# A change to a kernel

A Trainium2 kernel in raw Bass. Each change is traced through the code before it is run; then its result is given, and at the end why.

## The inputs

From the reference program:

~~~python
kernel_name = 'mk_gnn_preln_d1_gnn_r8_b2c915'
_drawn_inputs = setup_inputs
def setup_inputs(seed: int=0):
    np.random.seed(seed)
    _w = jnp.asarray
    def _rec_inputs():
        import jax
        import jax.numpy as jnp
        _gk = jax.random.key(seed)
        x = -0.000202 + 1 * jax.random.normal(jax.random.fold_in(_gk, 1), (6250, 128), jnp.float32)
        src = jax.random.randint(jax.random.fold_in(_gk, 2), (100000,), 0, 6250, jnp.int32)
        dst = jax.random.randint(jax.random.fold_in(_gk, 3), (100000,), 0, 6250, jnp.int32)
        _o = jnp.argsort(dst, stable=True)
        src = src[_o]
        dst = dst[_o]
        edge_attr_128 = 9.41057e-06 + 1 * jax.random.normal(jax.random.fold_in(_gk, 11), (100000, 128), jnp.float32)
        return (x, src, dst, edge_attr_128)
    x, src, dst, edge_attr_128 = _rec_inputs()
    def _L0_gnn_setup():
        import jax, jax.numpy as jnp
        import numpy as np
        ALPHA = 0.2
        N_NODES = 6250
        N_EDGES = 200000
        IN_F = 128
        OUT_F = 128
        key = jax.random.key(seed)
        k1, k2, k3, k4, k5 = jax.random.split(key, 5)
        x = jax.random.normal(k1, (N_NODES, IN_F), dtype=jnp.float32)
        edge = jax.random.randint(k2, (2, N_EDGES), 0, N_NODES, dtype=jnp.int64)
        edge_embed = jax.random.normal(k3, (N_EDGES, OUT_F), dtype=jnp.float32)
        a = jax.random.normal(k4, (OUT_F, IN_F + OUT_F), dtype=jnp.float32) * (1.414 * np.sqrt(2.0 / (OUT_F + IN_F + OUT_F)))
        a_2 = jax.random.normal(k5, (1, OUT_F), dtype=jnp.float32) * (1.414 * np.sqrt(2.0 / (1 + OUT_F)))
        return {'x': x, 'edge': edge, 'edge_embed': edge_embed, 'a': a, 'a_2': a_2}
    _L0_gnn_all = _L0_gnn_setup()
    _L0_gnn_in = {k: v for k, v in _L0_gnn_all.items() if k in ('a', 'a_2')}
    del _L0_gnn_all
    return {'x': x, 'src': src, 'dst': dst, 'edge_attr_128': edge_attr_128, 'L0_gnn_a': _L0_gnn_in['a'], 'L0_gnn_a_2': _L0_gnn_in['a_2']}
def setup_inputs(seed=0):
    import zlib
    import numpy as np
    out = dict(_drawn_inputs(seed))
    spreads = {}
    factors = {}
    for name, (base, spread) in spreads.items():
        noise = np.random.default_rng([zlib.crc32(name.encode()), seed]).standard_normal(out[name].shape)
        drawn = base * np.exp(spread * noise) if base else spread * noise
        out[name] = jnp.asarray(drawn.astype(out[name].dtype))
    for name, factor in factors.items():
        out[name] = (out[name] * factor).astype(out[name].dtype)
    return out
~~~

## The kernel

This version passes the check below. Parts that the changes do not touch are left out, as marked.

~~~python
from contextlib import ExitStack
import numpy as np
import concourse.bass as bass
from concourse import mybir
ALU = mybir.AluOpType
ACT = mybir.ActivationFunctionType
F32 = mybir.dt.float32
BF16 = mybir.dt.bfloat16
I16 = mybir.dt.int16
I32 = mybir.dt.int32
U32 = mybir.dt.uint32
AX_X = mybir.AxisListType.X
ENGINE = mybir.EngineType
P = 128
NODES, EDGES, FEAT = 6250, 100000, 128
EPS = 1e-5
SLOPE = 0.2
TINY = 1e-12
WINDOWS = -(-NODES // P)
BUCKETS = WINDOWS + 1
LAST_ROWS = NODES - (WINDOWS - 1) * P
COLS = EDGES // P
TAIL = EDGES - COLS * P
GT = 8
RG = 7
RT = GT * RG
ROUNDS = -(-(COLS + 1) // RT)
TILES = ROUNDS * RT
GROUPS = ROUNDS * RG
LAST_FULL = COLS - (GROUPS - 1) * GT
CHUNKS = [2, 4, 4, 2, 2]
assert sum(CHUNKS) == ROUNDS and RT >= BUCKETS - 1
FIRST = [sum(CHUNKS[:c]) for c in range(len(CHUNKS))]
STEP_ROUND = [FIRST[c] + c for c in range(len(CHUNKS))]
STEP_ROUNDS = ROUNDS + len(CHUNKS)
STEPS = STEP_ROUNDS * RG
MAXT = max(CHUNKS) * RT
SLOTS = 2 * RG
ROW = FEAT + 4
PROB, SRC = FEAT, FEAT + 1
SPAN = 9
ACT_PAIRS = 4
BB = 10
JUNK = 4
PER_BANK = 3
NO_CHECK = "the table's entries are clamped on chip"
FETCH = 5
AHEAD = 4
BLOCKS = -(-TILES // P)
PLAN = [
    ("count", 0), ("stats",), ("rank", 0), ("nodes",), ("feed", 0, 1), ("feed", 1, 1), ("feed", 2, 12),
    ("count", 1), ("rank", 1), ("feed", 14, 12), ("count", 2), ("feed", 26, 4), ("rank", 2),
    ("feed", 30, 5), ("count", 3), ("rank", 3), ("feed", 35, 7), ("count", 4), ("rank", 4),
    ("pairs", 0, 0, 3, 42, 4), ("pairs", 1, 0, 5, 54, 4), ("pairs", 2, 0, 5, 74, 4),
    ("pairs", 3, 0, 1, 94, 4), ("pairs", 3, 1, 3, 98, 0), ("pairs", 4, 0, 3, 98, 0),
]
def stretches(c, r0, r1):
    cuts = {r0, r1} | {r for r in (CHUNKS[c] - 1, CHUNKS[c]) if r0 < r < r1}
    if c == 0 and r0 == 0:
        cuts.add(1)
    cuts = sorted(cuts)
    return list(zip(cuts, cuts[1:]))
def run_feeds(engine, g0, n, feed_group):
    if n == 1:
        feed_group(g0)
    else:
        with engine.Fori(g0, g0 + n) as g:
            feed_group(g)
def run_pairs(engine, c, r0, r1, g0, per, step, feed_group):
    after = {(j + 1) * RG // per - 1: j for j in range(per)}
    for lo, hi in stretches(c, r0, r1):
        def body(r):
            for k in range(RG):
                step(c, r, k)
                if k in after:
                    feed_group(g0 - per * r0 + per * r + after[k])
        if hi - lo == 1:
            body(lo)
        else:
            with engine.Fori(lo, hi) as r:
                body(r)
def hot_buffer(k):
    return 2 if k == RG - 1 else k % 2
def gnn_kernel(nc, x, src, edge_attr, a, a_2, out):
    ctx = ExitStack()
    with ctx:
        def sb(name, shape, dt):
            return ctx.enter_context(nc.sbuf_tensor(name, shape, dt))
        def sem(name):
            return ctx.enter_context(nc.semaphore(name))
        ordered = nc.dram_tensor("ordered_rows", [TILES * P, ROW], F32, kind="Internal").ap()
        self_part = nc.dram_tensor("self_part", [P, WINDOWS * ROW], F32, kind="Internal").ap()
        places = nc.dram_tensor("places", [TILES, P], BF16, kind="Internal").ap()
        feed = sb("feed", [P, SLOTS * GT * ROW], F32)
        back = sb("back", [P, SLOTS * GT * ROW], F32)
        acc = sb("acc", [P, (BUCKETS + SPAN - 1) * ROW], F32)
        node_id = sb("node_id", [P, BUCKETS * ROW], I16)
        table = sb("table", [65, STEPS * GT], I32)
        hots = sb("hots", [P, 3 * GT, P], F32)
        dist = sb("dist", [P, ACT_PAIRS, P], BF16)
        place_rows = sb("place_rows", [P, RG, GT * P], BF16)
        place_hot = sb("place_hot", [P, GT * P], BF16)
        window = sb("window", [P, GT], F32)
        chosen = sb("chosen", [P, GT, BUCKETS], F32)
        score_parts = sb("score_parts", [P, 3, BUCKETS], BF16)
        score_rest = sb("score_rest", [P, BUCKETS], F32)
        src_row = sb("src_row", [P, TILES], I32)
        src16 = sb("src16", [P, TILES], I16)
        bucket = sb("bucket", [P, TILES], BF16)
        dest = sb("dest", [P, SLOTS * GT], U32)
        junk = sb("junk", [P, JUNK, P], F32)
        edge_w = sb("edge_w", [P, FEAT], F32)
# ... lines 113 to 118 left out
        ones_bf = sb("ones_bf", [P, P], BF16)
        zeros = sb("zeros", [1, PER_BANK * (FEAT + 1)], BF16)
        lane = sb("lane", [P, 1], F32)
        bucket_no = sb("bucket_no", [P, BUCKETS], F32)
# ... lines 123 to 140 left out
        count = half[:, BUCKETS * MAXT:2 * BUCKETS * MAXT]
# ... lines 142 to 154 left out
        psum = ctx.enter_context(nc.psum_tensor("psum", [P, 8 * 512], F32))
        psum_sets = psum[:, 0:6 * 512].rearrange("p (s b f) -> p s b f", s=2, b=3)
        SCORES, RANKS = 6, 7
        def bank(b, lo, n, rows=P):
            return psum[0:rows, b * 512 + lo:b * 512 + lo + n]
        names = """x_loaded a_loaded src_loaded pool_set released landed fed vec hots_done ends_done shift_done picks_done picks_added
# ... lines 161 to 163 left out
            edge_dots place_hot_done window_copied selected zed_done node_scores leaky_done prob_done tagged act_hot dve_hot dist_done
            step_done acc_done scaled_done scaledT_done scaledT_copied out_ready self_added result_done
            final_loaded stored""".split()
        (x_loaded, a_loaded, src_loaded, pool_set, released, landed, fed, vec, hots_done, ends_done, shift_done, picks_done, picks_added,
         started_done, pairs_done, table_done, place_made, placeT_done, placeT_copied, place_stored,
         weights_step, weights_copied, stats_done, mean_done, var_done, std_done, rstd_done, centred_done,
         centredT_done, centredT_copied, self_done, self_copied, self_saved, parts_done, acc_zero,
         edge_dots, place_hot_done, window_copied, selected, zed_done, node_scores, leaky_done, prob_done, tagged, act_hot, dve_hot, dist_done,
         step_done, acc_done, scaled_done, scaledT_done, scaledT_copied, out_ready, self_added, result_done,
         final_loaded, stored) = (sem(n) for n in names)
        load_sem = [sem(f"load{k}") for k in range(RG)]
        place_sem = [sem(f"place{k}") for k in range(RG)]
        scattered = [sem(f"scattered{k}") for k in range(RG)]
        back_sem = [sem(f"back{k}") for k in range(RG)]
        feed_g = feed[:, :].rearrange("p (g r) -> p g r", r=GT * ROW)
        back_g = back[:, :].rearrange("p (g r) -> p g r", r=GT * ROW)
        edge_cols = edge_attr[0:COLS * P, :].rearrange("(p t) f -> p t f", t=COLS)
        ordered_g = ordered.rearrange("(g p u) r -> g p (u r)", p=P, u=GT)
        acc_w = acc[:, :].rearrange("p (w r) -> p w r", r=ROW)
        fin_x = feed[:, WINDOWS * ROW:2 * WINDOWS * ROW].rearrange("p (w r) -> p w r", r=ROW)
        stage = hots[:, 0:RG, :]
        stageT = hots[:, RG:2 * RG, :]
        def x_windows(dst):
            whole = x[0:(WINDOWS - 1) * P, :].rearrange("(w p) f -> p w f", p=P)
            return ((dst[:, 0:WINDOWS - 1, 0:FEAT], whole),
                    (dst[0:LAST_ROWS, WINDOWS - 1, 0:FEAT], x[(WINDOWS - 1) * P:NODES, :]))
        WIN, SLOT, PLACE = 0, 32, 64
        MOST = {WIN: (BUCKETS - 1) * ROW, SLOT: (SLOTS * GT - 1) * ROW, PLACE: 5 * 512 + 2 * (FEAT + 1)}
        def load_pairs(engine, S, what, lo, n):
            got = []
            for at in range(lo, lo + n, 4):
                _, vals = nc.values_load_multi_w_load_instructions(
                    table[what:what + 1, bass.ds(S * GT + at, min(4, lo + n - at))], engines=[engine],
                    min_val=0, max_val=MOST[what], skip_runtime_bounds_check_because=NO_CHECK)
                got += vals
            return got
        def step_no(c, r, k):
            return (STEP_ROUND[c] + r) * RG + k
        def row_tags(slot):
            return feed_g[:, bass.ds(slot, 1), :].rearrange("p g (u r) -> p (g u) r", r=ROW)
        block = ctx.enter_context(nc.Block())
        @block.sync
        def _(sp):
            def load(g, slot, k):
                sp.dma_start(row_tags(slot)[:, :, 0:FEAT], edge_cols[:, bass.ds(g * GT, GT), :])\
                  .then_inc(load_sem[k], 16)
            def load_places(g, k):
                rows = places[bass.ds(g * GT, GT), :].rearrange("(a t) p -> a (t p)", a=1)
                sp.dma_start(place_rows[:, k, :], rows.to_broadcast([P, GT * P])).then_inc(place_sem[k], 16)
# ... lines 213 to 227 left out
            for k in range(AHEAD):
                load_places(k, k)
            def pass_on(r, k, first, last=False):
                g = r * RG + k
                sp.wait_ge(load_sem[k], 16 * (r + 1))
                sp.wait_ge(place_sem[k], 16 * (r + 1))
                sp.sem_inc(landed, 1)
                if last and k + AHEAD >= RG:
                    return
                if not first or k + AHEAD >= RG:
                    sp.wait_ge(leaky_done, g + AHEAD - RG + 1)
                load_places(g + AHEAD, (k + AHEAD) % RG)
# ... lines 240 to 242 left out
            with sp.Fori(1, ROUNDS - 2) as r:
                for k in range(RG):
                    pass_on(r, k, False)
                    sp.wait_ge(scattered[k], 16 * GT * r)
                    load((r + 1) * RG + k, ((r + 1) % 2) * RG + k, k)
            r = ROUNDS - 2
            for k in range(RG):
                pass_on(r, k, False)
                sp.wait_ge(scattered[k], 16 * GT * r)
                slot = ((r + 1) % 2) * RG + k
                if k < RG - 1:
# ... lines 254 to 263 left out
            for k in range(RG):
                sp.wait_ge(scattered[k], 16 * GT * ROUNDS)
            sp.wait_ge(self_saved, 16)
            sp.dma_start(feed[:, 0:WINDOWS * ROW], self_part).then_inc(final_loaded, 16)
            for dst, part in x_windows(fin_x):
                sp.dma_start(dst, part).then_inc(final_loaded, 16)
# ... lines 270 to 277 left out
        def _(pool):
# ... lines 279 to 313 left out
            def scatter_round(r, parity):
                for k in range(RG):
                    slot = parity * RG + k
                    pool.wait_ge(fed, r * RG + k + 1)
                    if not isinstance(r, int) or r > 0:
                        pool.wait_ge(scattered[k], r * (16 * GT))
                    pool.sem_inc(released, 1)
                    for u in range(GT):
                        n = slot * GT + u
                        pool.indirect_dma_start(
                            out=ordered, out_offset=bass.IndirectOffsetOnAxis(ap=dest[:, n:n + 1], axis=0),
                            in_=feed[:, n * ROW:(n + 1) * ROW], in_offset=None,
                        ).then_inc(scattered[k], 16)
            scatter_round(0, 0)
            scatter_round(1, 1)
# ... lines 329 to 332 left out
        def _(act):
# ... lines 334 to 366 left out
            def scale_rows(g):
                tags = row_tags(g % SLOTS)
                act.wait_ge(leaky_done, g + 1)
                act.activation(tags[:, :, PROB], leaky[:, bass.ds(g % 2, 1), :].rearrange("p a t -> p (a t)"),
                               ACT.Exp, scale=-1.0).then_inc(prob_done, 1)
                act.activation(tags[:, :, SRC], src16[:, bass.ds(g * GT, GT)], ACT.Copy).then_inc(tagged, 1)
                act.wait_ge(prob_done, g + 1)
                for u in range(GT):
                    emb = tags[:, u, 0:FEAT]
                    last = act.activation(emb, emb, ACT.Copy, scale=tags[:, u, PROB:PROB + 1])
                last.then_inc(fed, 1)
            def feed_group(g):
                if not isinstance(g, int) or g > 0:
                    scale_rows(g - 1)
                if isinstance(g, int) and g == GROUPS - 1:
                    scale_rows(g)
            def read_back(c, r, k):
                g = (FIRST[c] + r) * RG + k
                act.dma_start(back_g[:, bass.ds(((FIRST[c] + r) % 2) * RG + k, 1), :],
                              ordered_g[bass.ds(g, 1), :, :].rearrange("g p r -> p g r")).then_inc(back_sem[k], 16)
            def start_chunk(c):
                if c == 0:
                    act.wait_ge(table_done, len(CHUNKS))
                    act.wait_ge(pool_set, 24)
                else:
                    act.wait_ge(step_done, STEP_ROUND[c] * RG)
                for q in range(RG):
                    act.wait_ge(scattered[q], 16 * GT * (FIRST[c] + CHUNKS[c]))
                for q in range(FETCH):
                    read_back(c, 0, q)
            def step(c, r, k):
                S, n = step_no(c, r, k), CHUNKS[c]
                slots = load_pairs(ENGINE.Activation, S, SLOT, 0, ACT_PAIRS)
                wins = load_pairs(ENGINE.Activation, S, WIN, 0, ACT_PAIRS)
                later = not isinstance(S, int) or S >= 2
                if later:
                    act.wait_ge(step_done, S - 1)
                ahead = (r, k + FETCH) if k + FETCH < RG else (r + 1, k + FETCH - RG)
                if not isinstance(r, int) or ahead[0] < n:
                    read_back(c, *ahead)
                if not isinstance(r, int) or r < n:
                    act.wait_ge(back_sem[k], 16 * (FIRST[c] + r + 1))
                if not isinstance(S, int) or S > 0:
                    act.wait_ge(act_hot, ACT_PAIRS * S)
                for u in range(ACT_PAIRS):
                    act.activation(dist[:, u, :], node_id[:, bass.ds(wins[u], P)], ACT.Abs, scale=-1.0,
                                   bias=back[:, bass.ds(slots[u] + SRC, 1)]).then_inc(dist_done, 1)
                act.wait_ge(dist_done, ACT_PAIRS * (S + 1))
                for u in range(ACT_PAIRS):
                    act.activation(hots[:, hot_buffer(k) * GT + u, :], dist[:, u, :], ACT.Relu, bias=1.0,
                                   scale=-1.0).then_inc(act_hot, 1)
            for what, *at in PLAN:
                if what == "stats":
                    nodes()
                elif what == "feed":
                    run_feeds(act, *at, feed_group)
                elif what == "pairs":
                    if at[1] == 0:
                        start_chunk(at[0])
                    run_pairs(act, *at, step, feed_group)
            with act.Fori(0, WINDOWS // RG) as i:
                for k in range(RG):
                    act.wait_ge(scaledT_done, RG * i + k + 1)
                    act.copy(stageT[:, k, :], bank(k, 0, P)).then_inc(scaledT_copied, 1)
        @block.tensor
        def _(pe):
# ... lines 433 to 447 left out
            def rank_sums(c):
                pe.wait_ge(ends_done, c + 1)
                pe.matmul(bank(RANKS, 0, BUCKETS), below[:, :], ends[:, 1:BUCKETS + 1], start=True, stop=False)
                pe.matmul(bank(RANKS, 0, BUCKETS), above[:, :], ends[:, 0:BUCKETS], start=False, stop=True)
                pe.matmul(bank(RANKS, 64, 1, BUCKETS), ends[:, 0:BUCKETS], ones_bf[:, 0:1], start=True, stop=True)\
                  .then_inc(shift_done, 1)
            def pick_sums(c, i):
                tiles = CHUNKS[c] * RT
                first = isinstance(i, int) and i == 0
                for k in range(BB):
                    pe.wait_ge(picks_done, c * BUCKETS + i * BB + k + 1)
                    pe.matmul(bank(RANKS, P, tiles), ident[:, :], picked[:, k * tiles:(k + 1) * tiles],
                              start=first and k == 0, stop=k == BB - 1, skip_group_check=True)\
                      .then_inc(picks_added, 1)
            def table_sums(c):
                npairs = CHUNKS[c] * RT + RT
                pe.wait_ge(started_done, c + 1)
                pe.matmul(bank(RANKS, P, npairs, 65), ones_bf[0:BUCKETS, 0:65], started[:, 0:npairs],
                          start=True, stop=True).then_inc(pairs_done, 1)
            def products(i):
                for k in range(RG):
                    pe.wait_ge(centred_done, RG * i + k + 1)
                    pe.transpose(bank(k, 0, P), stage[:, k, :], ident[:, :]).then_inc(centredT_done, 1)
                for k in range(RG):
                    pe.wait_ge(centredT_copied, RG * i + k + 1)
                    pe.matmul(bank(k, P, FEAT + 1), stageT[:, k, :], A1w[:, :], start=True, stop=True)\
                      .then_inc(self_done, 1)
            def look_up(g):
                pe.wait_ge(place_hot_done, g + 1)
                for u in range(GT):
                    for part in range(3):
                        last = pe.matmul(bank(SCORES, u * BUCKETS, BUCKETS), place_hot[:, u * P:(u + 1) * P],
                                         score_parts[:, part, :], start=part == 0, stop=part == 2)
                last.then_inc(node_scores, 1)
            def feed_group(g):
                if not isinstance(g, int) or g < GROUPS - 1:
                    look_up(g + 1)
            def step(c, r, k):
                S = step_no(c, r, k)
                slots = load_pairs(ENGINE.PE, S, SLOT, 0, GT)
                outs = load_pairs(ENGINE.PE, S, PLACE, 0, GT)
                if not isinstance(S, int) or S >= 2:
                    pe.wait_ge(acc_done, S - 1)
                for b in range(3):
                    pe.matmul(psum_sets[:, bass.ds(S % 2, 1), b, 0:PER_BANK * (FEAT + 1)], zeros[:, 0:P], zeros[:, :],
                              start=True, stop=False, skip_group_check=True)
                for u in range(GT):
                    if u == 0:
                        pe.wait_ge(act_hot, ACT_PAIRS * (S + 1))
                    if u == ACT_PAIRS:
                        pe.wait_ge(dve_hot, (GT - ACT_PAIRS) * (S + 1))
                    last = pe.matmul(psum[:, bass.ds(outs[u], FEAT + 1)], hots[:, hot_buffer(k) * GT + u, :],
                                     back[:, bass.ds(slots[u], FEAT + 1)], start=False, stop=u == GT - 1,
                                     skip_group_check=True)
                last.then_inc(step_done, 1)
            for what, *at in PLAN:
                if what == "count":
                    rank_sums(at[0])
                elif what == "rank" and at[0] == 0:
                    pe.wait_ge(weights_copied, 5)
                    products(0)
                    pick_sums(0, 0)
                    with pe.Fori(1, BUCKETS // BB) as i:
                        products(i)
                        pick_sums(0, i)
# ... lines 513 to 524 left out
                elif what == "pairs":
                    run_pairs(pe, *at, step, feed_group)
            pe.wait_ge(acc_done, STEPS)
            with pe.Fori(0, WINDOWS // RG) as i:
                for k in range(RG):
# ... lines 530 to 535 left out
        def _(dve):
            made = [0]
            def done(ins):
                made[0] += 1
                ins.then_inc(vec, 1)
                dve.wait_ge(vec, made[0])
            dve.wait_ge(src_loaded, 32)
            dve.wait_ge(pool_set, 20)
            dve.tensor_copy(src16[:, :], src_row[:, :]).then_inc(vec, 1)
            tmp = picked[:, 0:TILES].bitcast(I32)
            dve.tensor_scalar(tmp, src_row[:, :], 7, None, ALU.arith_shift_right).then_inc(vec, 1)
            dve.wait_ge(vec, 2)
            made[0] = 2
            done(dve.tensor_copy(bucket[:, :], tmp))
# ... lines 550 to 552 left out
            def count_chunk(c):
                t0, tiles = FIRST[c] * RT, CHUNKS[c] * RT
                with dve.Fori(0, BUCKETS // BB) as i:
                    for k in range(BB):
                        dve.tensor_scalar(hot[:, bass.ds((i * BB + k) * tiles, tiles)], bucket[:, t0:t0 + tiles],
                                          bucket_no[:, bass.ds(i * BB + k, 1)], None, ALU.is_equal)\
                           .then_inc(hots_done, 1)
                dve.wait_ge(hots_done, BUCKETS * (c + 1))
                flat = BUCKETS * tiles
                done(dve.tensor_tensor_scan(count[:, 0:flat], hot[:, 0:flat], hot[:, 0:flat], 0.0, ALU.add, ALU.max))
                by_bucket = count[:, 0:flat].rearrange("p (b t) -> p b t", t=tiles)
                dve.tensor_copy(ends[:, 1:BUCKETS + 1], by_bucket[:, :, tiles - 1]).then_inc(ends_done, 1)
            def rank_chunk(c):
                t0, tiles = FIRST[c] * RT, CHUNKS[c] * RT
                dve.wait_ge(shift_done, c + 1)
                done(dve.tensor_scalar(shift[:, :], bank(RANKS, 0, BUCKETS), -1.0, None, ALU.add))
                def pick(i, k, first):
                    at = bass.ds((i * BB + k) * tiles, tiles)
                    n = c * BUCKETS + i * BB + k
                    if not first:
                        dve.wait_ge(picks_added, n - BB + 1)
                    dve.scalar_tensor_tensor(out=picked[:, k * tiles:(k + 1) * tiles], in0=count[:, at],
                                             scalar=shift[:, bass.ds(i * BB + k, 1)], in1=hot[:, at],
                                             op0=ALU.add, op1=ALU.mult).then_inc(picks_done, 1)
                for k in range(BB):
                    pick(0, k, c == 0)
# ... lines 579 to 585 left out
                dve.tensor_scalar(pa, ri, low + mid, low + mid, ALU.arith_shift_right, ALU.logical_shift_left)\
                   .then_inc(vec, 1)
                dve.tensor_scalar(pb, ri, P - 1, mid, ALU.bitwise_and, ALU.logical_shift_left).then_inc(vec, 1)
                dve.tensor_scalar(pc, ri, low, GT - 1, ALU.arith_shift_right, ALU.bitwise_and).then_inc(vec, 1)
                made[0] += 3
                dve.wait_ge(vec, made[0])
                done(dve.tensor_tensor(pa, pa, pb, ALU.bitwise_or))
                done(dve.tensor_tensor(pa, pa, pc, ALU.bitwise_or))
                done(dve.tensor_scalar(src_row[:, t0:t0 + tiles], pa, float(FIRST[c] * RT * P), None, ALU.add))
                npairs = tiles + RT
                fp = first_pair
                done(dve.tensor_copy(first_pair_i[:, :], bank(RANKS, 64, 1, BUCKETS)))
                done(dve.tensor_scalar(first_pair_i[:, :], first_pair_i[:, :], low, None, ALU.arith_shift_right))
                done(dve.tensor_copy(fp[:, 0:1], first_pair_i[:, :]))
                done(dve.tensor_scalar(fp[:, 1:2], fp[:, 0:1], float(tiles - 1), lane[0:BUCKETS, :], ALU.min, ALU.add))
                dve.tensor_scalar(started[:, 0:npairs], pair_no[0:BUCKETS, 0:npairs], fp[:, 1:2], None, ALU.is_ge)\
                   .then_inc(started_done, 1)
                dve.wait_ge(pairs_done, c + 1)
                win, tile, wrap = (v[:, 0:npairs] for v in (row_win, row_tile, row_wrap))
                done(dve.tensor_scalar(win, bank(RANKS, P, npairs, 65), -1.0, None, ALU.add))
                done(dve.tensor_tensor(tile, pair_no[0:65, 0:npairs], win, ALU.subtract))
                done(dve.tensor_scalar(tile, tile, float(tiles - 1), float((FIRST[c] % 2) * RT), ALU.min, ALU.add))
                for _ in range((tiles + RT - 1) // (SLOTS * GT)):
                    done(dve.tensor_scalar(wrap, tile, float(SLOTS * GT), float(-SLOTS * GT), ALU.is_ge, ALU.mult))
                    done(dve.tensor_tensor(tile, tile, wrap, ALU.add))
                s0 = STEP_ROUND[c] * RG
                at = slice(s0 * GT, s0 * GT + npairs)
                dve.tensor_scalar(table[WIN:WIN + 1, at], win[WIN:WIN + 1], float(ROW), None, ALU.mult).then_inc(vec, 1)
                dve.tensor_scalar(table[SLOT:SLOT + 1, at], tile[SLOT:SLOT + 1], float(ROW), None, ALU.mult)\
                   .then_inc(vec, 1)
                made[0] += 2
                dve.wait_ge(vec, made[0])
                dve.wait_ge(pool_set, 22)
                steps = win.rearrange("q (s n) -> q s n", n=GT)
                since = tile.rearrange("q (s n) -> q s n", n=GT)
                done(dve.tensor_tensor(since, steps, steps[:, :, 0:1].to_broadcast([65, npairs // GT, GT]), ALU.subtract))
                wide = FEAT + 1
                done(dve.tensor_scalar(wrap, tile, float(PER_BANK), float(512 - PER_BANK * wide), ALU.is_ge, ALU.mult))
                done(dve.tensor_scalar(win, tile, float(2 * PER_BANK), float(512 - PER_BANK * wide), ALU.is_ge, ALU.mult))
                done(dve.tensor_tensor(wrap, wrap, win, ALU.add))
                done(dve.tensor_tensor(wrap, wrap, psum_set[:, (s0 % 2) * GT:(s0 % 2) * GT + npairs], ALU.add))
                done(dve.scalar_tensor_tensor(out=wrap, in0=tile, scalar=float(wide), in1=wrap, op0=ALU.mult, op1=ALU.add))
                dve.tensor_copy(table[PLACE:PLACE + 1, at], wrap[PLACE:PLACE + 1]).then_inc(table_done, 1)
                dve.wait_ge(table_done, c + 1)
            def node_stats():
                dve.wait_ge(x_loaded, 32)
                dve.wait_ge(pool_set, 23)
                for w in range(WINDOWS):
                    dve.bn_stats(stats[:, w * 6:(w + 1) * 6], acc[:, w * ROW:w * ROW + FEAT]).then_inc(stats_done, 1)
                dve.wait_ge(stats_done, WINDOWS)
                both = stats.rearrange("p (w s) -> p w s", s=6)
                mean, var, half_gap = moments[:, :, 0], moments[:, :, 1], kept[:, :]
                dve.tensor_tensor(mean, both[:, :, 1], both[:, :, 4], ALU.add).then_inc(vec, 1)
                dve.tensor_tensor(half_gap, both[:, :, 1], both[:, :, 4], ALU.subtract).then_inc(vec, 1)
                dve.tensor_tensor(var, both[:, :, 2], both[:, :, 5], ALU.add).then_inc(vec, 1)
                made[0] += 3
                dve.wait_ge(vec, made[0])
                done(dve.tensor_scalar(mean, mean, -0.5, None, ALU.mult))
                done(dve.tensor_scalar(half_gap, half_gap, 0.5, None, ALU.mult))
                done(dve.tensor_tensor(half_gap, half_gap, half_gap, ALU.mult))
                dve.scalar_tensor_tensor(out=var, in0=var, scalar=1.0 / FEAT, in1=half_gap, op0=ALU.mult,
                                         op1=ALU.add).then_inc(var_done, 1)
                dve.wait_ge(std_done, 1)
                dve.reciprocal(rstd[:, :], rstd[:, :]).then_inc(rstd_done, 1)
            def nodes():
                dve.wait_ge(self_copied, WINDOWS)
                full, rest = acc_w[:, 0:WINDOWS, FEAT], score_rest[:, 0:WINDOWS]
                done(dve.tensor_copy(score_parts[:, 0, 0:WINDOWS], full))
                done(dve.tensor_tensor(rest, full, score_parts[:, 0, 0:WINDOWS], ALU.subtract))
                done(dve.tensor_copy(score_parts[:, 1, 0:WINDOWS], rest))
                done(dve.tensor_tensor(rest, rest, score_parts[:, 1, 0:WINDOWS], ALU.subtract))
                dve.tensor_copy(score_parts[:, 2, 0:WINDOWS], rest).then_inc(parts_done, 1)
                dve.wait_ge(parts_done, 1)
                dve.wait_ge(weights_copied, 5)
                start_group(0)
            def start_group(g):
                slot = g % SLOTS
                dve.wait_ge(landed, g + 1)
                dve.tensor_scalar(place_hot[:, :], place_rows[:, bass.ds(g % RG, 1), :].rearrange("p a n -> p (a n)"),
                                  lane[:, :], None, ALU.is_equal).then_inc(place_hot_done, 1)
                dve.tensor_copy(window[:, :], bucket[:, bass.ds(g * GT, GT)]).then_inc(window_copied, 1)
                for u in range(GT):
                    if u == 0 and (not isinstance(g, int) or g > 0):
                        dve.wait_ge(edge_dots, g * GT)
                    if u == JUNK:
                        dve.wait_ge(edge_dots, g * GT + JUNK)
                    dve.scalar_tensor_tensor(out=junk[:, u % JUNK, :],
                                             in0=feed[:, bass.ds((slot * GT + u) * ROW, FEAT)],
                                             scalar=1.0, in1=edge_w[:, :], op0=ALU.mult, op1=ALU.mult,
                                             accum_out=edge_score[:, u:u + 1]).then_inc(edge_dots, 1)
            def end_group(g):
                dve.tensor_copy(dest[:, bass.ds((g % SLOTS) * GT, GT)], src_row[:, bass.ds(g * GT, GT)])
                dve.wait_ge(node_scores, g + 1)
                dve.wait_ge(window_copied, g + 1)
                for u in range(GT):
                    dve.scalar_tensor_tensor(out=chosen[:, u, :], in0=bucket_no[:, :], scalar=window[:, u:u + 1],
                                             in1=bank(SCORES, u * BUCKETS, BUCKETS), op0=ALU.is_equal, op1=ALU.mult,
                                             accum_out=node_part[:, u:u + 1]).then_inc(selected, 1)
                dve.wait_ge(selected, (g + 1) * GT)
                dve.wait_ge(edge_dots, (g + 1) * GT)
                if not isinstance(g, int) or g > 0:
                    dve.wait_ge(leaky_done, g)
                dve.tensor_tensor(zed[:, :], node_part[:, :], edge_score[:, :], ALU.add).then_inc(zed_done, 1)
                dve.wait_ge(zed_done, g + 1)
                if not isinstance(g, int) or g > 1:
                    dve.wait_ge(prob_done, g - 1)
                dve.scalar_tensor_tensor(out=leaky[:, bass.ds(g % 2, 1), :].rearrange("p a t -> p (a t)"),
                                         in0=zed[:, :], scalar=SLOPE, in1=zed[:, :],
                                         op0=ALU.mult, op1=ALU.max).then_inc(leaky_done, 1)
            def feed_group(g):
                end_group(g)
                if not isinstance(g, int) or g < GROUPS - 1:
                    start_group(g + 1)
            def add_step(S):
                first_win, = load_pairs(ENGINE.DVE, S, WIN, 0, 1)
                last_win, = load_pairs(ENGINE.DVE, S, WIN, GT - 1, 1)
                dve.wait_ge(step_done, S + 1)
                if not isinstance(S, int) or S > 0:
                    dve.wait_ge(acc_done, S)
                sums = acc[:, bass.ds(first_win, SPAN * ROW)]\
                    .rearrange("p (b w r) -> p b w r", b=SPAN // PER_BANK, w=PER_BANK)[:, :, :, 0:FEAT + 1]
                new = psum_sets[:, bass.ds(S % 2, 1), :, 0:PER_BANK * (FEAT + 1)]\
                    .rearrange("p s b (w f) -> p (s b) w f", w=PER_BANK)
                with dve.If(last_win - first_win >= PER_BANK * ROW):
                    dve.tensor_tensor(sums[:, 1:], sums[:, 1:], new[:, 1:], ALU.add)
                dve.tensor_tensor(sums[:, 0], sums[:, 0], new[:, 0], ALU.add).then_inc(acc_done, 1)
            def step(c, r, k):
                S = step_no(c, r, k)
                lag = not isinstance(S, int) or S >= 2
                if isinstance(S, int) and S == 0:
                    dve.wait_ge(self_saved, 16)
                    dve.memset(acc[:, :], 0.0).then_inc(acc_zero, 1)
                    dve.wait_ge(acc_zero, 1)
                    dve.wait_ge(pool_set, 24)
                wins = load_pairs(ENGINE.DVE, S, WIN, ACT_PAIRS, GT - ACT_PAIRS)
                slots = load_pairs(ENGINE.DVE, S, SLOT, ACT_PAIRS, GT - ACT_PAIRS)
                if not isinstance(r, int) or r < CHUNKS[c]:
                    dve.wait_ge(back_sem[k], 16 * (FIRST[c] + r + 1))
                if lag:
                    dve.wait_ge(step_done, S - 1)
                for u in range(ACT_PAIRS, GT):
                    dve.tensor_scalar(hots[:, hot_buffer(k) * GT + u, :], node_id[:, bass.ds(wins[u - ACT_PAIRS], P)],
                                      back[:, bass.ds(slots[u - ACT_PAIRS] + SRC, 1)], None, ALU.is_equal)\
                       .then_inc(dve_hot, 1)
                if lag:
                    add_step(S - 2)
            for what, *at in PLAN:
                if what == "count":
                    count_chunk(at[0])
                elif what == "rank":
                    rank_chunk(at[0])
                elif what == "stats":
                    node_stats()
                elif what == "nodes":
                    nodes()
                elif what == "feed":
                    run_feeds(dve, *at, feed_group)
                elif what == "pairs":
                    run_pairs(dve, *at, step, feed_group)
            add_step(STEPS - 2)
            add_step(STEPS - 1)
            dve.wait_ge(acc_done, STEPS)
            total = acc_w[:, 0:WINDOWS, PROB]
            done(dve.tensor_scalar(denom[:, :], total, 0.0, TINY, ALU.is_equal, ALU.mult))
            done(dve.tensor_tensor(denom[:, :], denom[:, :], total, ALU.add))
            done(dve.reciprocal(inv[:, :], denom[:, :]))
            done(dve.tensor_tensor(kept[:, :], total, inv[:, :], ALU.mult))
            dve.wait_ge(final_loaded, 48)
            with dve.Fori(0, WINDOWS // RG) as i:
                for k in range(RG):
                    w = RG * i + k
                    dve.tensor_scalar(stage[:, k, :], acc[:, bass.ds(w * ROW, FEAT)], inv[:, bass.ds(w, 1)], None,
                                      ALU.mult).then_inc(scaled_done, 1)
                for k in range(RG):
                    w = RG * i + k
# ... lines 761 to 770 left out
_INS = [("x", F32), ("src", I32), ("edge_attr_128", F32), ("L0_gnn_a", F32), ("L0_gnn_a_2", F32)]
def kernel(x, src, dst, edge_attr_128, L0_gnn_a, L0_gnn_a_2):
# ... lines 773 to 777 left out
    for name, dt in _INS:
        arr = np.ascontiguousarray(given[name])
        arrays[f"in_{name}"] = arr
        args.append(nc.dram_tensor(f"in_{name}", arr.shape, dt, kind="ExternalInput").ap())
    args.append(nc.dram_tensor("out_0", (NODES, FEAT), F32, kind="ExternalOutput").ap())
# ... lines 783 to 786 left out
~~~

## The check

Each version is built for the chip and then run in the instruction-level simulator with its race detector on. The run must end, and the outputs must be finite and agree with the reference within bounds. A version can fail by a data race, a semaphore race, a deadlock, NaN or inf, wrong values, a read of memory that it has not written, or a refusal by the build. The simulator fills memory that was never written with NaN and refuses most reads of bytes that still belong to an earlier tile.

## Change 1, to the kernel above

~~~diff
--- before.py
+++ after.py
@@ -50,9 +50,9 @@
 PLAN = [
     ("count", 0), ("stats",), ("rank", 0), ("nodes",), ("feed", 0, 1), ("feed", 1, 1), ("feed", 2, 12),
     ("count", 1), ("rank", 1), ("feed", 14, 12), ("count", 2), ("feed", 26, 4), ("rank", 2),
-    ("feed", 30, 5), ("count", 3), ("rank", 3), ("feed", 35, 7), ("count", 4), ("rank", 4),
-    ("pairs", 0, 0, 3, 42, 4), ("pairs", 1, 0, 5, 54, 4), ("pairs", 2, 0, 5, 74, 4),
-    ("pairs", 3, 0, 1, 94, 4), ("pairs", 3, 1, 3, 98, 0), ("pairs", 4, 0, 3, 98, 0),
+    ("feed", 30, 5), ("count", 3), ("rank", 3), ("feed", 35, 7), ("count", 4), ("rank", 4), ("feed", 42, 4),
+    ("pairs", 0, 0, 3, 46, 4), ("pairs", 1, 0, 5, 58, 4), ("pairs", 2, 0, 5, 78, 4),
+    ("pairs", 3, 0, 3, 98, 0), ("pairs", 4, 0, 3, 98, 0),
 ]
 def stretches(c, r0, r1):
     cuts = {r0, r1} | {r for r in (CHUNKS[c] - 1, CHUNKS[c]) if r0 < r < r1}
@@ -79,6 +79,8 @@
         else:
             with engine.Fori(lo, hi) as r:
                 body(r)
+def early(c):
+    return 0 < c < len(CHUNKS) - 1
 def hot_buffer(k):
     return 2 if k == RG - 1 else k % 2
 def gnn_kernel(nc, x, src, edge_attr, a, a_2, out):
@@ -95,7 +97,7 @@
         back = sb("back", [P, SLOTS * GT * ROW], F32)
         acc = sb("acc", [P, (BUCKETS + SPAN - 1) * ROW], F32)
         node_id = sb("node_id", [P, BUCKETS * ROW], I16)
-        table = sb("table", [65, STEPS * GT], I32)
+        table = sb("table", [65, STEPS * GT * 2], I32)
         hots = sb("hots", [P, 3 * GT, P], F32)
         dist = sb("dist", [P, ACT_PAIRS, P], BF16)
         place_rows = sb("place_rows", [P, RG, GT * P], BF16)
@@ -187,16 +189,21 @@
             whole = x[0:(WINDOWS - 1) * P, :].rearrange("(w p) f -> p w f", p=P)
             return ((dst[:, 0:WINDOWS - 1, 0:FEAT], whole),
                     (dst[0:LAST_ROWS, WINDOWS - 1, 0:FEAT], x[(WINDOWS - 1) * P:NODES, :]))
-        WIN, SLOT, PLACE = 0, 32, 64
-        MOST = {WIN: (BUCKETS - 1) * ROW, SLOT: (SLOTS * GT - 1) * ROW, PLACE: 5 * 512 + 2 * (FEAT + 1)}
+        HOT, PRODUCT, ADD = 0, 32, 64
+        LAST_WIN, LAST_SLOT = (BUCKETS - 1) * ROW, (SLOTS * GT - 1) * ROW
+        MOST = {HOT: (LAST_WIN, LAST_SLOT), PRODUCT: (LAST_SLOT, 5 * 512 + (PER_BANK - 1) * (FEAT + 1)),
+                ADD: (LAST_WIN, LAST_WIN)}
         def load_pairs(engine, S, what, lo, n):
             got = []
-            for at in range(lo, lo + n, 4):
+            for at in range(2 * lo, 2 * (lo + n), 8):
                 _, vals = nc.values_load_multi_w_load_instructions(
-                    table[what:what + 1, bass.ds(S * GT + at, min(4, lo + n - at))], engines=[engine],
-                    min_val=0, max_val=MOST[what], skip_runtime_bounds_check_because=NO_CHECK)
+                    table[what:what + 1, bass.ds(S * (2 * GT) + at, min(8, 2 * (lo + n) - at))], engines=[engine],
+                    min_val=0, max_val=max(MOST[what]), skip_runtime_bounds_check_because=NO_CHECK)
                 got += vals
-            return got
+            first, second = (
+                [nc.s_assert_within(v, 0, most, skip_runtime_bounds_check_because=NO_CHECK) for v in got[e::2]]
+                for e, most in enumerate(MOST[what]))
+            return first, second
         def step_no(c, r, k):
             return (STEP_ROUND[c] + r) * RG + k
         def row_tags(slot):
@@ -384,23 +391,30 @@
                 g = (FIRST[c] + r) * RG + k
                 act.dma_start(back_g[:, bass.ds(((FIRST[c] + r) % 2) * RG + k, 1), :],
                               ordered_g[bass.ds(g, 1), :, :].rearrange("g p r -> p g r")).then_inc(back_sem[k], 16)
+            def scattered_chunk(c):
+                for q in range(RG):
+                    act.wait_ge(scattered[q], 16 * GT * (FIRST[c] + CHUNKS[c]))
             def start_chunk(c):
+                if early(c):
+                    return
                 if c == 0:
                     act.wait_ge(table_done, len(CHUNKS))
                     act.wait_ge(pool_set, 24)
                 else:
                     act.wait_ge(step_done, STEP_ROUND[c] * RG)
-                for q in range(RG):
-                    act.wait_ge(scattered[q], 16 * GT * (FIRST[c] + CHUNKS[c]))
+                scattered_chunk(c)
                 for q in range(FETCH):
                     read_back(c, 0, q)
             def step(c, r, k):
                 S, n = step_no(c, r, k), CHUNKS[c]
-                slots = load_pairs(ENGINE.Activation, S, SLOT, 0, ACT_PAIRS)
-                wins = load_pairs(ENGINE.Activation, S, WIN, 0, ACT_PAIRS)
+                wins, slots = load_pairs(ENGINE.Activation, S, HOT, 0, ACT_PAIRS)
                 later = not isinstance(S, int) or S >= 2
                 if later:
                     act.wait_ge(step_done, S - 1)
+                if isinstance(r, int) and r == n and c + 1 < len(CHUNKS) and early(c + 1) and 1 <= k <= FETCH:
+                    if k == 1:
+                        scattered_chunk(c + 1)
+                    read_back(c + 1, 0, k - 1)
                 ahead = (r, k + FETCH) if k + FETCH < RG else (r + 1, k + FETCH - RG)
                 if not isinstance(r, int) or ahead[0] < n:
                     read_back(c, *ahead)
@@ -484,8 +498,7 @@
                     look_up(g + 1)
             def step(c, r, k):
                 S = step_no(c, r, k)
-                slots = load_pairs(ENGINE.PE, S, SLOT, 0, GT)
-                outs = load_pairs(ENGINE.PE, S, PLACE, 0, GT)
+                slots, outs = load_pairs(ENGINE.PE, S, PRODUCT, 0, GT)
                 if not isinstance(S, int) or S >= 2:
                     pe.wait_ge(acc_done, S - 1)
                 for b in range(3):
@@ -609,23 +622,28 @@
                     done(dve.tensor_scalar(wrap, tile, float(SLOTS * GT), float(-SLOTS * GT), ALU.is_ge, ALU.mult))
                     done(dve.tensor_tensor(tile, tile, wrap, ALU.add))
                 s0 = STEP_ROUND[c] * RG
-                at = slice(s0 * GT, s0 * GT + npairs)
-                dve.tensor_scalar(table[WIN:WIN + 1, at], win[WIN:WIN + 1], float(ROW), None, ALU.mult).then_inc(vec, 1)
-                dve.tensor_scalar(table[SLOT:SLOT + 1, at], tile[SLOT:SLOT + 1], float(ROW), None, ALU.mult)\
+                pairs = table[:, s0 * 2 * GT:(s0 * GT + npairs) * 2].rearrange("q (n e) -> q n e", e=2)
+                steps = win.rearrange("q (s n) -> q s n", n=GT)
+                since = tile.rearrange("q (s n) -> q s n", n=GT)
+                adds = pairs[ADD:ADD + 1].rearrange("q (s n) e -> q s n e", n=GT)[:, :, 0, :]
+                row = float(ROW)
+                dve.tensor_scalar(pairs[HOT:HOT + 1, :, 0], win[HOT:HOT + 1], row, None, ALU.mult).then_inc(vec, 1)
+                dve.tensor_scalar(pairs[HOT:HOT + 1, :, 1], tile[HOT:HOT + 1], row, None, ALU.mult).then_inc(vec, 1)
+                dve.tensor_scalar(pairs[PRODUCT:PRODUCT + 1, :, 0], tile[PRODUCT:PRODUCT + 1], row, None, ALU.mult)\
                    .then_inc(vec, 1)
-                made[0] += 2
+                dve.tensor_scalar(adds[:, :, 0], steps[ADD:ADD + 1, :, 0], row, None, ALU.mult).then_inc(vec, 1)
+                made[0] += 4
                 dve.wait_ge(vec, made[0])
                 dve.wait_ge(pool_set, 22)
-                steps = win.rearrange("q (s n) -> q s n", n=GT)
-                since = tile.rearrange("q (s n) -> q s n", n=GT)
                 done(dve.tensor_tensor(since, steps, steps[:, :, 0:1].to_broadcast([65, npairs // GT, GT]), ALU.subtract))
+                done(dve.tensor_scalar(adds[:, :, 1], since[ADD:ADD + 1, :, GT - 1], row, None, ALU.mult))
                 wide = FEAT + 1
                 done(dve.tensor_scalar(wrap, tile, float(PER_BANK), float(512 - PER_BANK * wide), ALU.is_ge, ALU.mult))
                 done(dve.tensor_scalar(win, tile, float(2 * PER_BANK), float(512 - PER_BANK * wide), ALU.is_ge, ALU.mult))
                 done(dve.tensor_tensor(wrap, wrap, win, ALU.add))
                 done(dve.tensor_tensor(wrap, wrap, psum_set[:, (s0 % 2) * GT:(s0 % 2) * GT + npairs], ALU.add))
                 done(dve.scalar_tensor_tensor(out=wrap, in0=tile, scalar=float(wide), in1=wrap, op0=ALU.mult, op1=ALU.add))
-                dve.tensor_copy(table[PLACE:PLACE + 1, at], wrap[PLACE:PLACE + 1]).then_inc(table_done, 1)
+                dve.tensor_copy(pairs[PRODUCT:PRODUCT + 1, :, 1], wrap[PRODUCT:PRODUCT + 1]).then_inc(table_done, 1)
                 dve.wait_ge(table_done, c + 1)
             def node_stats():
                 dve.wait_ge(x_loaded, 32)
@@ -696,18 +714,20 @@
                 end_group(g)
                 if not isinstance(g, int) or g < GROUPS - 1:
                     start_group(g + 1)
-            def add_step(S):
-                first_win, = load_pairs(ENGINE.DVE, S, WIN, 0, 1)
-                last_win, = load_pairs(ENGINE.DVE, S, WIN, GT - 1, 1)
-                dve.wait_ge(step_done, S + 1)
-                if not isinstance(S, int) or S > 0:
-                    dve.wait_ge(acc_done, S)
+            def add_step(S, loaded=None):
+                (first_win,), (others,) = loaded or load_pairs(ENGINE.DVE, S, ADD, 0, 1)
                 sums = acc[:, bass.ds(first_win, SPAN * ROW)]\
                     .rearrange("p (b w r) -> p b w r", b=SPAN // PER_BANK, w=PER_BANK)[:, :, :, 0:FEAT + 1]
                 new = psum_sets[:, bass.ds(S % 2, 1), :, 0:PER_BANK * (FEAT + 1)]\
                     .rearrange("p s b (w f) -> p (s b) w f", w=PER_BANK)
-                with dve.If(last_win - first_win >= PER_BANK * ROW):
+                def wait():
+                    dve.wait_ge(step_done, S + 1)
+                    if not isinstance(S, int) or S > 0:
+                        dve.wait_ge(acc_done, S)
+                with dve.If(others >= PER_BANK * ROW):
+                    wait()
                     dve.tensor_tensor(sums[:, 1:], sums[:, 1:], new[:, 1:], ALU.add)
+                wait()
                 dve.tensor_tensor(sums[:, 0], sums[:, 0], new[:, 0], ALU.add).then_inc(acc_done, 1)
             def step(c, r, k):
                 S = step_no(c, r, k)
@@ -717,18 +737,15 @@
                     dve.memset(acc[:, :], 0.0).then_inc(acc_zero, 1)
                     dve.wait_ge(acc_zero, 1)
                     dve.wait_ge(pool_set, 24)
-                wins = load_pairs(ENGINE.DVE, S, WIN, ACT_PAIRS, GT - ACT_PAIRS)
-                slots = load_pairs(ENGINE.DVE, S, SLOT, ACT_PAIRS, GT - ACT_PAIRS)
+                wins, slots = load_pairs(ENGINE.DVE, S, HOT, ACT_PAIRS, GT - ACT_PAIRS)
+                if lag:
+                    add_step(S - 2, load_pairs(ENGINE.DVE, S - 2, ADD, 0, 1))
                 if not isinstance(r, int) or r < CHUNKS[c]:
                     dve.wait_ge(back_sem[k], 16 * (FIRST[c] + r + 1))
-                if lag:
-                    dve.wait_ge(step_done, S - 1)
                 for u in range(ACT_PAIRS, GT):
                     dve.tensor_scalar(hots[:, hot_buffer(k) * GT + u, :], node_id[:, bass.ds(wins[u - ACT_PAIRS], P)],
                                       back[:, bass.ds(slots[u - ACT_PAIRS] + SRC, 1)], None, ALU.is_equal)\
                        .then_inc(dve_hot, 1)
-                if lag:
-                    add_step(S - 2)
             for what, *at in PLAN:
                 if what == "count":
                     count_chunk(at[0])
~~~

### Trace

1. Hunks in order.
   - PLAN: `("feed", 42, 4)` is added. The pairs feeds shift to 46, 58 and 78, and chunk 3's two entries merge with per=0.
   - `early(c)` is added, true for c = 1, 2, 3.
   - `table` goes from `[65, STEPS * GT]` to twice that many columns.
   - Rows become HOT 0, PRODUCT 32 and ADD 64, holding interleaved pairs. `load_pairs` reads up to 8 values per load and returns two lists.
   - ACT: `scattered_chunk` is added. The first five read-backs of chunks 1..3 move into steps k = 1..5 of the previous chunk's extra round.
   - PE loads PRODUCT.
   - `rank_chunk` writes the interleaved columns.
   - `add_step` takes preloaded values, and its waits move into and after the `If`.
   - The DVE step calls `add_step(S - 2)` before the hot writes and drops its own `step_done` wait.

2. Constants. COLS=781, RT=56, ROUNDS=14, GROUPS=98, BUCKETS=50. FIRST = 0,2,6,10,12. STEP_ROUND = 0,3,8,13,16. STEPS=133. Feeds run 0..41, then 42..45, 46..57 (3x4), 58..77 and 78..97 (5x4), so each group occurs once. Group 97 falls in chunk 2 at r=4, a single-trip stretch, so it is an int and the ACT branch `g == GROUPS - 1` is taken. With per=0, `after` is empty and nothing divides by zero.

3. Can the early wait on `scattered` hang?
   - Chunk 1 needs rounds 0..5, groups 0..41. ACT has already scaled up to 44 before pairs 0.
   - Chunk 2 needs groups up to 69. At c=1, r=4, k=1, `feed_group(74)` has run, so 73 is scaled.
   - Chunk 3 needs up to 83. At c=2, r=4, k=1, 93 is scaled.
   - Pool waits only on `fed` and earlier `scattered` in the printed lines, so these waits are met. Pool also waits for round r-1 of the same k before issuing round r, so increments from different rounds cannot be mistaken for one another.

4. Do early read-backs overwrite live `back` slots?
   - Every FIRST is even, so round 0 of the next chunk uses slots 0..6.
   - The extra round n reads tiles at least 56n+8k-49 and at most 56n-1, all in round n-1, slots 7..13.
   - Slot q of the even half was last read at step (n-1, q). At (n, k), ACT has waited `step_done >= S - 1`, which is past that step, and PE's step follows both `act_hot` and `dve_hot`.
   - For c=0 at k=1, S=15 and the wait is 14, so steps 0..13 are done. This closes.
   - In the next chunk, step (0,2) loads slot 7 after its own S-2, so after all earlier steps.
   - Is `back_sem[q]` still one DMA at a time? ACT waited for the previous value at (n-1, q). Chunk 4 keeps the ordinary start, since `early(4)` is false and the previous extra round skips it. Each read-back is issued once.

5. Table contents. Chunk c covers (CHUNKS+1)*7 steps, 133 in all. HOT gets win and tile columns, PRODUCT gets tile, then the place. ADD gets first win and, from `since[..., GT - 1]`, last minus first. The four `vec` increments match `made[0] += 4`, and the wait stands before `since` overwrites `tile`. ADD entries 1..7 of a step stay unwritten, but `load_pairs(..., ADD, 0, 1)` reads only columns 16S and 16S+1. DVE waited `vec` for both. The writes keep the input's partition, at starts 0, 32 and 64.

6. Bounds. `acc`: 49\*132 + 9\*132 = 58\*132, exactly its width. Slots: 111\*132+129 is under 14784. Places: 2560+258+129 is under 4096. HOT 4..7 reads columns 8..15 of the 16. The build's treatment of eight values in one load is not visible in the printed lines.

7. Does DVE lose protection of `hots`? Buffers by k are 0,1,0,1,0,1,2. Step S reuses S-2 or S-3. `add_step(S - 2)` waits `step_done >= S - 1` outside the `If` as well, before the hot writes. At S=2 it waits for 1, and PE's step 0 needed only hots already made. PE's step S needs `acc_done >= S - 1`, given by that same add. At S=132 the wait is 131. The two adds touch disjoint `acc` rows, and the increment sits on the later one. No race or cycle.

8. Space. Is the doubled `table` affordable? A `[65, N]` tensor takes its bytes on all partitions: 133\*8\*2\*4 = 8512, up 4256. Printed SBUF tensors, bytes per partition:
   - `feed` 59136 + `back` 59136 + `acc` 30624 + `node_id` 13200 = 162096
   - `table` 8512 → 170608; `hots` 12288 → 182896; `dist` 1024 → 183920
   - `place_rows` 14336 → 198256; `place_hot` 2048 → 200304
   - `window` 32, `chosen` 1600, `score_parts` 300, `score_rest` 200 → 202436
   - `src_row` 3136, `src16` 1568, `bucket` 1568, `dest` 448 → 209156
   - `junk` 2048, `edge_w` 512, `ones_bf` 256, `zeros` 774, `lane` 4, `bucket_no` 200 → 212950

   The Trainium skill's SBUF page gives 224 KiB less 16 KiB of descriptor scratch, about 208 KiB, which is 212992. Only 42 bytes remain.

9. Are there undisplayed tensors above 42 bytes? `leaky` (64), `zed`, `edge_score` and `node_part` (32 each) live while feed groups run between steps, when `feed`, `back`, `acc` and `hots` are all live. They could hide there only in padding columns. `ident` is also needed throughout, and as a full matrix takes at least 256 bytes. `A1w` and others come on top. The old version's printed sum was 208694, leaving 4298 for the rest. The change takes 4256 of that and shrinks nothing. The declarations and the construction of `nc` are partly left out, so a smaller scratch cannot be excluded.

10. Weighing. Steps 3 to 7 close the ordering, the values and the bounds. The riskiest new access is the early `read_back(c + 1, 0, k - 1)`, closed by `act.wait_ge(step_done, S - 1)` and `scattered_chunk`. The fault that would be met first, on every schedule, is allocation: with the stated usable size the SBUF total exceeds the limit by at least a few hundred bytes. The forecast is a refusal by the build for lack of space, with doubt only about the reserve actually taken.

Verdict before the run: the build refuses it (chance of passing: 36 in 100).

### Result

The version passed the check.

## Why change 1 passed

A near version deadlocked:

~~~text
DeadlockException: Deadlock detected!
simulate(): machine quiescent with 5 timeline(s) still parked — deadlock:
  Core 0: PL waits for ACT, ACT waits for PL.
  The program has branches, so an instruction said to be still to come may never run.
  Core 0: PL is stuck at I-1267 (EventSemaphore, just before kernel.py:330): fed (Sem106) is 69 and must be >= 70. ACT I-5612 (Activation, kernel.py:383) would add 1, but comes 22 instructions after I-5550, where ACT is stuck; 20 more instructions would add to it.
[cut]
~~~

From that version to this one:

~~~diff
--- before.py
+++ after.py
@@ -51,7 +51,7 @@
     ("count", 0), ("stats",), ("rank", 0), ("nodes",), ("feed", 0, 1), ("feed", 1, 1), ("feed", 2, 12),
     ("count", 1), ("rank", 1), ("feed", 14, 12), ("count", 2), ("feed", 26, 4), ("rank", 2),
-    ("feed", 30, 5), ("count", 3), ("rank", 3), ("feed", 35, 7), ("count", 4), ("rank", 4),
-    ("pairs", 0, 0, 3, 42, 4), ("pairs", 1, 0, 5, 54, 4), ("pairs", 2, 0, 5, 74, 4),
-    ("pairs", 3, 0, 1, 94, 4), ("pairs", 3, 1, 3, 98, 0), ("pairs", 4, 0, 3, 98, 0),
+    ("feed", 30, 5), ("count", 3), ("rank", 3), ("feed", 35, 7), ("count", 4), ("rank", 4), ("feed", 42, 4),
+    ("pairs", 0, 0, 3, 46, 4), ("pairs", 1, 0, 5, 58, 4), ("pairs", 2, 0, 5, 78, 4),
+    ("pairs", 3, 0, 3, 98, 0), ("pairs", 4, 0, 3, 98, 0),
 ]
 def stretches(c, r0, r1):
@@ -412,8 +412,8 @@
                 if later:
                     act.wait_ge(step_done, S - 1)
-                if isinstance(r, int) and r == n and c + 1 < len(CHUNKS) and early(c + 1) and k < FETCH:
-                    if k == 0:
+                if isinstance(r, int) and r == n and c + 1 < len(CHUNKS) and early(c + 1) and 1 <= k <= FETCH:
+                    if k == 1:
                         scattered_chunk(c + 1)
-                    read_back(c + 1, 0, k)
+                    read_back(c + 1, 0, k - 1)
                 ahead = (r, k + FETCH) if k + FETCH < RG else (r + 1, k + FETCH - RG)
                 if not isinstance(r, int) or ahead[0] < n:
~~~

The riskiest point is ACT's early `scattered_chunk(c + 1)`. It needs chunk `c + 1`'s groups scattered; those need `fed`, which ACT itself raises. By the code, every group in it must be scaled earlier in ACT's program order.

Chunk 2 ends at group 69, so Pool needs `fed` at 70. The near version waited at c=1, r=4, k=0. With `("pairs", 1, 0, 5, 54, 4)`, the last `feed_group` before it is 69. That scales 68 and leaves `fed` at 69. Group 69 is scaled by `feed_group(70)`, which follows step k=0. ACT waits for Pool's scatters and Pool for ACT. The message prints that pair: `fed` 69, needing 70, with ACT's increment behind the instruction where it is stuck.

In the passing version, `("pairs", 1, 0, 5, 58, 4)` and `k == 1` put `feed_group(74)` ahead of the wait, so `fed` is 74. Chunk 1 needs 42 and ACT has 45 before pairs begin. Chunk 3 needs 84 and has 94. By the count, either edit alone gives enough: 73 from the plan with k=0, exactly 70 from k=1 with the old plan; neither was run.

The early read-backs do not overwrite rows in use. `act.wait_ge(step_done, S - 1)` puts each after the previous chunk's last read of those slots.

On a chip. No chip run of this version is shown, and a pass in the simulator leaves that open.

The trace in hindsight. Steps 8 to 10 went wrong. The printed sum, 212950 bytes, recounts correctly. Step 8 then took "about 208 KiB, which is 212992" as the builder's limit, and step 10 ranked the overflow as met "on every schedule". Step 9 had itself said that "a smaller scratch cannot be excluded", so certainty was not earned. The build accepted the kernel. Given those printed tensors plus the further ones step 9 names, this build's limit was likely above 212992. The skill page's 16 KiB reserve is not shown to be what this build took. The printed code gives only some of the tensor sizes and not the scratch setting, so it supported only a doubt.

Step 3 had the deciding deadlock check and closed it correctly, but left the margin unstated: 74 against 70.

Step 7 says hots step S reuses S-2 or S-3. For k = 6, buffer 2 is reused from S-7. The conclusion stands, since the wait covers all three. Step 4 says the load of slot 7 at step (0,2) comes after all earlier steps. The wait covers only steps up to S-2. Step (0,1) may still run, but it reads tiles no higher than 15 of its own chunk, in slots 0 and 1, so that conclusion stands too.

To carry over. When an engine's wait is moved earlier and its satisfaction depends on that same engine's later work through another queue, count the increments issued before the wait in each stretch, here `fed` against the last group of the next chunk. A space total that relies on an unprinted reserve supports a doubt, not a certain refusal.
